# A change to a kernel

A Trainium2 kernel in raw Bass. Each change is traced through the code before it is run; then its result is given, and at the end why.

## The inputs

From the reference program:

~~~python
kernel_name = 'mk_rec_standalone_d1_rec_r8_c5f4e7'
~~~

The reference program's inputs, by name, type and shape:

~~~text
r_strength: float32 [1024, 4, 4]
r_x: float32 [1024, 256]
L0_rec_er_W1: float32 [256, 256]
L0_rec_er_b1: float32 [256]
L0_rec_er_g1: float32 [256]
L0_rec_er_be1: float32 [256]
L0_rec_er_W2: float32 [2048, 256]
L0_rec_er_b2: float32 [2048]
L0_rec_ei_W1: float32 [256, 256]
L0_rec_ei_b1: float32 [256]
L0_rec_ei_g1: float32 [256]
L0_rec_ei_be1: float32 [256]
L0_rec_ei_W2: float32 [2048, 256]
L0_rec_ei_b2: float32 [2048]
L0_rec_Wq_r: float32 [512, 512]
L0_rec_bq_r: float32 [512]
L0_rec_Wq_i: float32 [512, 512]
L0_rec_bq_i: float32 [512]
L0_rec_Wk_r: float32 [512, 512]
L0_rec_bk_r: float32 [512]
L0_rec_Wk_i: float32 [512, 512]
L0_rec_bk_i: float32 [512]
L0_rec_Wv_r: float32 [512, 512]
L0_rec_bv_r: float32 [512]
L0_rec_Wv_i: float32 [512, 512]
L0_rec_bv_i: float32 [512]
L0_rec_Wo_r: float32 [512, 512]
L0_rec_bo_r: float32 [512]
L0_rec_Wo_i: float32 [512, 512]
L0_rec_bo_i: float32 [512]
L0_rec_int_Wr: float32 [4, 512, 512]
L0_rec_int_Wi: float32 [4, 512, 512]
L0_rec_meas_Mr: float32 [512, 512]
L0_rec_meas_Mi: float32 [512, 512]
L0_rec_post_W: float32 [512, 512]
L0_rec_post_b: float32 [512]
L0_rec_post_g: float32 [512]
L0_rec_post_be: float32 [512]
~~~

## The kernel

This version passes the check below. Parts that the changes do not touch are left out, as marked.

~~~python
from contextlib import ExitStack
import concourse.bass as bass
from concourse import mybir
P = 128
BANK = 512
NB = 8
F32 = mybir.dt.float32
F32R = mybir.dt.float32r
ACT = mybir.ActivationFunctionType
ALU = mybir.AluOpType
AX_X = mybir.AxisListType.X
B, IN, HID, D, N, OUT, H = 1024, 256, 256, 512, 4, 512, 8
HD = D // H
TILES = B // P
KI = IN // P
KH = HID // P
KD = D // P
HC = P // HD
TQ = 256
NQ = B // TQ
G = TQ // 32
GH = G * HC
EPS_LN = 1e-5
EPS = 1e-8
RI = 2
class Ring:
    def __init__(self, readers):
        self.readers = readers
        self.per = {r: readers.count(r) for r in set(readers)}
    def nth(self, j):
        return self.readers[:j].count(self.readers[j])
    def bank(self, j):
        return j % NB
    def filled(self, j, it):
        return it * len(self.readers) + j + 1
    def before(self, j, it):
        if j >= NB:
            r = self.readers[j - NB]
            return r, it * self.per[r] + self.nth(j - NB) + 1 + self.per[r]
        last = max(k for k in range(len(self.readers)) if k % NB == j)
        r = self.readers[last]
        return r, it * self.per[r] + self.nth(last) + 1
def three(nc, out, lhs, rhs, first, last):
    (lh, ll), (rh, rl) = lhs, rhs
    nc.tensor.matmul(out, lh, rh, start=first, stop=False)
    nc.tensor.matmul(out, lh, rl, start=False, stop=False)
    return nc.tensor.matmul(out, ll, rh, start=False, stop=last)
# ... lines 48 to 53 stand in the diff
    with ExitStack() as ctx:
        E = ctx.enter_context
        sb = lambda name, shape, dt=F32: E(nc.sbuf_tensor(name, shape, dt))
        sem = lambda name: E(nc.semaphore(name))
        x_rows = sb("x_rows", [P, TILES, IN])
        xT = [sb(f"xT_{s}", [P, KI, B], F32R) for s in ("hi", "lo")]
        w1_rows = sb("w1_rows", [P, RI, KH, IN])
        w1T = [sb(f"w1T_{s}", [P, KI, RI, HID], F32R) for s in ("hi", "lo")]
        h = sb("h_rows", [P, TILES, RI, HID])
        w2f = sb("w2_rows", [P, RI, N * KD, HID])
        b1b = sb("b1_bcast", [P, RI, HID])
        g1b = sb("g1_bcast", [P, RI, HID])
        be1b = sb("be1_bcast", [P, RI, HID])
        brows = sb("bias_rows", [P, P])
        stats = sb("ln_stats", [P, TILES * RI, 6])
        mv = sb("ln_mean_var", [P, TILES * RI, 2])
        std = sb("ln_std", [P, TILES * RI])
        rstd = sb("ln_rstd", [P, TILES * RI])
        eps = sb("eps_ln", [P, 1])
        s_x, s_w1, s_w2, s_brow, s_vec = (sem(n) for n in ("x_in", "w1_in", "w2_in", "bias_rows_in", "ln_vectors_in"))
        s_id0, s_id, s_mask = sem("identity_zeroed"), sem("identity_ready"), sem("mask_ready")
        filled = sem("a_filled")
        freed = {"act": sem("a_freed_act"), "dve": sem("a_freed_dve")}
        s_hi = sem("a_hi_ready")
# ... lines 78 to 81 left out
        HJ = [(ri, k, q) for ri in range(RI) for k in range(KH) for q in range(TILES // 4)]
# ... lines 83 to 85 left out
        ring = Ring(["dve"] * (first_hT + len(HJ)))
        block = E(nc.Block())
        @block.sync
        def _(sp):
# ... lines 90 to 93 left out
            for v in bias_rows:
                n = v.shape[0] // P
                sp.dma_start(brows[row:row + n, :], v.rearrange("(r p) -> r p", p=P)).then_inc(s_brow, 16)
# ... lines 97 to 112 left out
        def _(pe):
            def take(j):
                if j >= NB:
                    pe.wait_ge(freed["dve"], j - NB + 1)
                return banks[ring.bank(j)]
            pe.wait_ge(s_id, 1)
            pe.wait_ge(s_x, 16)
            for j, (k, q) in enumerate(XJ):
                ps = take(j)
                for t in range(4):
                    mm = nc.tensor.transpose(ps[:, t * P:(t + 1) * P], x_rows[:, 4 * q + t, k * P:(k + 1) * P],
# ... lines 124 to 126 left out
            for ri in range(RI):
                ps = take(n_x + ri)
                for k in range(KI):
                    for m in range(KH):
                        mm = nc.tensor.transpose(ps[:, (k * KH + m) * P:(k * KH + m + 1) * P],
# ... lines 132 to 152 left out
        def _(act):
# ... lines 154 to 171 left out
            for j, (ri, k, q) in enumerate(HJ):
                jj = first_hT + j
# ... lines 174 to 177 left out
        def _(dve):
# ... lines 179 to 185 left out
            nc.vector.memset(const.eps[:], EPS).then_inc(s_eps, 1)
            for j, (k, q) in enumerate(XJ):
                dve.wait_ge(s_hi, j + 1)
                cols = slice(q * BANK, (q + 1) * BANK)
                nc.vector.tensor_tensor(xT[1][:, k, cols], banks[ring.bank(j)][:], f32(xT[0][:, k, cols]),
                                        ALU.subtract).then_inc(freed["dve"], 1)
            for ri in range(RI):
                dve.wait_ge(s_hi, n_x + ri + 1)
                nc.vector.tensor_tensor(w1T[1][:, :, ri, :],
                                        banks[ring.bank(n_x + ri)][:].rearrange("p (k f) -> p k f", k=KI),
                                        f32(w1T[0][:, :, ri, :]), ALU.subtract).then_inc(freed["dve"], 1)
            dve.wait_ge(filled, n_x + n_w1 + 1)
            nc.vector.tensor_copy(biasT[:], banks[ring.bank(n_x + n_w1)][:, 0:biasT.shape[1]]).then_inc(freed["dve"], 1)
# ... lines 199 to 201 left out
            for t in range(TILES):
                dve.wait_ge(filled, first_h + t + 1)
                link(nc.vector.tensor_tensor(h[:, t].rearrange("p r f -> p (r f)"), banks[ring.bank(first_h + t)][:],
                                             b1b[:].rearrange("p r f -> p (r f)"), ALU.add))
                nc.vector.bn_stats(stats[:, RI * t, :], h[:, t, 0]).then_inc(freed["dve"], 1)
# ... lines 207 to 212 left out
            for t in range(TILES):
                for ri in range(RI):
                    i = RI * t + ri
                    ins = nc.vector.tensor_scalar(h[:, t, ri], h[:, t, ri], mv[:, i, 0:1], rstd[:, i:i + 1],
                                                  ALU.subtract, ALU.mult)
                link(ins)
                link(nc.vector.tensor_tensor(h[:, t], h[:, t], g1b[:], ALU.mult))
                nc.vector.tensor_tensor(h[:, t], h[:, t], be1b[:], ALU.add).then_inc(s_ln, 1)
            for j, (ri, k, q) in enumerate(HJ):
                jj = first_hT + j
                dve.wait_ge(s_hi, n_x + n_w1 + j + 1)
                cols = slice(q * BANK, (q + 1) * BANK)
                nc.vector.tensor_tensor(hT[1][:, ri, k, cols], banks[ring.bank(jj)][:], f32(hT[0][:, ri, k, cols]),
                                        ALU.subtract).then_inc(freed["dve"], 1)
NP = 3
FOLD = NP * P
def stage_fold(nc, const, w2, banks, proj, biasT, bias_cols, c_dram):
    with ExitStack() as ctx:
# ... lines 231 to 344 stand in the diff
        sb = lambda name, shape, dt=F32: E(nc.sbuf_tensor(name, shape, dt))
        pair = lambda name, shape: [sb(f"{name}_{s}", shape, F32R) for s in ("hi", "lo")]
        sem = lambda name: E(nc.semaphore(name))
        SLOTS = 4
        KI_, KR_, NKI_ = 0, 1, 2
        fold_in = sb("fold_in", [P, SLOTS, KH * FOLD])
        fold = pair("fold", [P, RI, N, KH * FOLD])
        bias = sb("bias_chunk", [P, RI, NP, N])
        k_ = pair("k", [P, G, 3, P])
        q_ = pair("q", [P, RI, G, P])
        vT = sb("vT", [P, RI, G, P])
        v_ = pair("v", [P, G, HC, RI, HD])
        sq = sb("squares", [P, 2, GH // 2, 2, P])
        mag2 = sb("masked_mag2", [P, GH // 2, P])
        magc = sb("mag2", [P, GH, N])
        root = sb("magnitude", [P, GH, N])
        top = sb("row_max", [P, GH])
        dif = sb("minus_max", [P, GH, N])
        ex = sb("exps", [P, GH, N])
# ... lines 364 to 368 left out
        wT = pair("wT", [P, GH, P])
# ... lines 370 to 372 left out
        filled = sem("b_filled")
        freed = {"act": sem("b_freed_act"), "dve": sem("b_freed_dve")}
        s_hi, s_nki, s_sq = sem("b_hi_ready"), sem("minus_ki_ready"), sem("squares_ready")
        s_sum, s_msk = sem("mag2_summed"), sem("mag2_masked")
        s_mag, s_root, s_top, s_dif = sem("mag2_ready"), sem("magnitude_ready"), sem("max_ready"), sem("minus_max_ready")
        s_ex, s_den, s_rden, s_w, s_wt = (sem(n) for n in ("exps_ready", "exp_sum_ready", "inverse_ready", "weights_ready", "weights_turned_ready"))
        s_wthi, s_wtlo, s_wThi, s_wTlo = (sem(n) for n in ("weights_hi_ready", "weights_lo_ready", "wT_hi_ready", "wT_lo_ready"))
        s_out = sem("oT_stored")
        STEPS = KD * NQ
        VJ = [(ri, n) for ri in range(RI) for n in range(N)]
        KJ = [(ri, n) for ri in (1, 0) for n in range(N)]
        QJ = VJ
        OJ = [(h, gq) for h in range(HC) for gq in range(G // 4)]
        TJ = range(G // 2)
        SJ = range(GH // 2)
        kinds = (["act"] * len(VJ) + ["dve"] * len(KJ) + ["dve"] * len(QJ) + ["dve"] * len(OJ)
                 + ["dve"] * len(TJ) + ["act"] * len(SJ))
        ring = Ring(kinds)
        per, n_j = ring.per, len(kinds)
        j_k = len(VJ)
        j_q = j_k + len(KJ)
        j_o = j_q + len(QJ)
        j_t = j_o + len(OJ)
        j_s = j_t + len(TJ)
        n_hi = len(KJ) + len(QJ) + len(TJ)
        HB = GH // 4
        done = lambda j, it, r: (it + 1) * per[r] + ring.nth(j) + 1
        block = E(nc.Block())
        @block.sync
        def _(sp):
            def store(it):
# ... lines 404 to 416 stand in the diff
            sp.wait_ge(s_out, 16 * (STEPS + 2))
        @block.gpsimd
        def _(pool):
            def expand(it):
                pool.wait_ge(s_wtlo, it + 1)
                nc.gpsimd.tensor_tensor(wT[1][:].rearrange("p a (n t) -> p (a n) t", t=32),
                                        f32(wt_[1][:]).rearrange("p a n -> p (a n)").unsqueeze(2).to_broadcast([P, GH * N, 32]),
                                        const.mask[:].unsqueeze(1).to_broadcast([P, GH * N, 32]),
                                        ALU.mult).then_inc(s_wTlo, 1)
            with pool.Fori(0, KD) as c:
                with pool.Fori(0, NQ) as q:
                    it = c * NQ + q
                    expand(it)
                    pool.wait_ge(freed["dve"], done(j_k + N - 1, it, "dve"))
                    for s in range(2):
                        nc.gpsimd.tensor_tensor(k_[s][:, :, NKI_, :], const.zero[:].unsqueeze(2).to_broadcast([P, G, P]),
                                                f32(k_[s][:, :, KI_, :]), ALU.subtract).then_inc(s_nki, 1)
            expand(STEPS)
        @block.tensor
        def _(pe):
            def weighted_sum(it, j0, take):
                pe.wait_ge(s_wThi, it + 1)
                pe.wait_ge(s_wTlo, it + 1)
                for j, (h, gq) in enumerate(OJ):
                    ps = take(j0 + j)
                    for g4 in range(4):
# ... lines 443 to 445 left out
                        mm = three(nc, ps[:, g4 * P:(g4 + 1) * P], lhs, rhs, True, True)
                    mm.then_inc(filled, 1)
            with pe.Fori(0, KD) as c:
                with pe.Fori(0, NQ) as q:
                    it = c * NQ + q
                    toks = bass.ds(q * TQ, TQ)
                    def take(j):
                        r, v = ring.before(j, it)
                        pe.wait_ge(freed[r], v)
                        return banks[ring.bank(j)]
                    for j0, pr, jobs in ((0, 2, VJ), (j_k, 1, KJ), (j_q, 0, QJ)):
                        for j, (ri, n) in enumerate(jobs):
                            if pr == 2:
                                pe.wait_ge(s_flo, (c + 1) * len(VJ) + j + 1)
                            ps = take(j0 + j)
                            for kh in range(KH):
                                f0 = kh * FOLD + pr * P
                                mm = three(nc, ps[:, 0:TQ], [f[:, ri, n, f0:f0 + P] for f in fold],
                                           [x[:, ri, kh, toks] for x in hT], kh == 0, kh == KH - 1)
                            mm.then_inc(filled, 1)
                    weighted_sum(it, j_o, take)
                    pe.wait_ge(freed["act"], done(j_k - 1, it, "act"))
                    for j in TJ:
                        ps = take(j_t + j)
                        for g2 in range(2):
                            for ri in range(RI):
                                o = (ri * 2 + g2) * P
                                mm = nc.tensor.transpose(ps[:, o:o + P], vT[:, ri, 2 * j + g2, :], const.ident[:])
                        mm.then_inc(filled, 1)
                    pe.wait_ge(freed["dve"], done(j_o - 1, it, "dve"))
                    pe.wait_ge(s_nki, 2 * it + 2)
                    for j in SJ:
                        ps = take(j_s + j)
                        for x in range(2):
                            gh = 2 * j + x
                            h, g = gh // G, gh % G
                            rows = slice(h * HD, (h + 1) * HD)
                            out = ps[:, x * 2 * P:(x + 1) * 2 * P]
                            for ri, ks in ((0, slice(KR_, NKI_ + 1)), (1, slice(KI_, KR_ + 1))):
                                mm = three(nc, out, [t[rows, ri, g, :] for t in q_],
                                           [t[rows, g, ks, :].rearrange("p s f -> p (s f)") for t in k_],
                                           ri == 0, ri == 1)
                        mm.then_inc(filled, 1)
            pe.wait_ge(freed["act"], (STEPS + 1) * per["act"])
            weighted_sum(STEPS, 0, lambda j: banks[j])
        @block.scalar
        def _(act):
            nc.scalar.activation(const.scratch[:, 0:1], const.eps[:], ACT.Identity).then_inc(freed["act"], per["act"])
            def magnitudes(it):
                act.wait_ge(s_mag, 2 * it + 2)
                nc.scalar.activation(root[:], magc[:], ACT.Sqrt, bias=const.eps[:]).then_inc(s_root, 1)
# ... lines 497 to 534 stand in the diff
        def _(dve):
            nc.vector.memset(const.scratch[:, 1:2], 0.0).then_inc(freed["dve"], per["dve"])
            nc.vector.memset(const.scratch[:, 2:3], 0.0).then_inc(s_flo, len(VJ))
            nc.vector.memset(const.scratch[:, 3:4], 0.0).then_inc(s_out, 16)
            nc.vector.memset(f32(v_[0][:]), 0.0)
            nc.vector.memset(f32(v_[1][:]), 0.0)
            nc.vector.memset(magc[:], 0.0).then_inc(s_mag, 2)
            def softmax_a(it):
                dve.wait_ge(s_root, it + 1)
                nc.vector.tensor_reduce(top[:], root[:], AX_X, ALU.max).then_inc(s_top, 1)
                dve.wait_ge(s_top, it + 1)
                nc.vector.tensor_tensor(dif[:], root[:], top[:].unsqueeze(2).to_broadcast([P, GH, N]),
                                        ALU.subtract).then_inc(s_dif, 1)
            def softmax_b(it):
                dve.wait_ge(s_ex, it + 1)
                nc.vector.tensor_reduce(den[:], ex[:], AX_X, ALU.add).then_inc(s_den, 1)
                dve.wait_ge(s_den, it + 1)
                nc.vector.reciprocal(rden[:], den[:]).then_inc(s_rden, 1)
                dve.wait_ge(s_rden, it + 1)
                nc.vector.tensor_tensor(w[:], ex[:], rden[:].unsqueeze(2).to_broadcast([P, GH, N]),
                                        ALU.mult).then_inc(s_w, 1)
                dve.wait_ge(s_w, it + 1)
                for n in range(N):
                    for m in range(N):
                        ins = nc.vector.tensor_copy(wt[m * 32:(m + 1) * 32, :, n], w[n * 32:(n + 1) * 32, :, m])
                        ins.then_inc(s_wt, 1)
                dve.wait_ge(s_wt, N * N * (it + 1))
                nc.vector.tensor_copy(wt_[0][:], wt[:]).then_inc(s_wthi, 1)
                dve.wait_ge(s_wthi, it + 1)
                nc.vector.tensor_tensor(wt_[1][:], wt[:], f32(wt_[0][:]), ALU.subtract).then_inc(s_wtlo, 1)
                nc.vector.tensor_tensor(wT[0][:].rearrange("p a (n t) -> p (a n) t", t=32),
                                        f32(wt_[0][:]).rearrange("p a n -> p (a n)").unsqueeze(2).to_broadcast([P, GH * N, 32]),
                                        const.mask[:].unsqueeze(1).to_broadcast([P, GH * N, 32]),
                                        ALU.mult).then_inc(s_wThi, 1)
            def outputs(j0, fill):
                for j, (h, gq) in enumerate(OJ):
                    dve.wait_ge(filled, fill + j + 1)
# ... lines 572 to 621 stand in the diff
        sb = lambda name, shape, dt=F32: E(nc.sbuf_tensor(name, shape, dt))
        pair = lambda name, shape: [sb(f"{name}_{s}", shape, F32R) for s in ("hi", "lo")]
        sem = lambda name: E(nc.semaphore(name))
        TT = TQ // P
        rows = sb("int_rows", [P, 3, KD, D])
        woT = pair("woT", [P, RI, KD, D])
        wT = pair("intT", [P, 3, KD, D])
        o_in = sb("out_in", [P, RI, KD, TQ])
        o_ = pair("out", [P, RI, KD, TQ])
        a_f = sb("attn_f", [P, 2, 3, KD, TQ])
        a_ = pair("attn", [P, 3, KD, TQ])
        k1 = sb("k1", [P, TT, D])
        z = sb("z_out", [P, TT, RI, D])
        s_wo, s_int, s_oin = sem("wo_in"), sem("int_in"), sem("out_in_ready")
        s_sums = sem("int_sums_ready")
        s_tf, s_thi, s_tlo = sem("turn_filled"), sem("turn_hi"), sem("turn_lo")
# ... lines 638 to 643 left out
        TJ = [(w, m) for w in range(3) for m in range(KD)]
        AJ = [(ri, m) for ri in range(RI) for m in range(KD)]
        ZB = 2
        n_t, n_a, n_z = len(TJ), len(AJ), 3 * TT
# ... lines 648 to 654 left out
        def _(sp):
            def load_out(n, q):
                for ri in range(RI):
                    for hh in range(HC):
                        src = o_view[q, :, ri * HD:(ri + 1) * HD, hh, bass.ds(n, 1), :].rearrange("c p a t -> p (a c) t")
                        sp.dma_start(o_in[hh * HD:(hh + 1) * HD, ri], src).then_inc(s_oin, 16)
            def store(n, q):
                wait_apart(sp, s_z, RI * TT * (n * NQ + q + 1))
                sp.dma_start(z_view[bass.ds(n, 1), q].rearrange("a p k f -> (a p) k f"),
                             z[:].rearrange("p k r d -> p k (r d)")).then_inc(s_st, 16)
# ... lines 665 to 694 left out
        def _(pe):
            def turns(jobs, j0):
                for j, (w, m) in enumerate(jobs):
                    ps = banks[ZB + j % 6]
                    at_least(pe, s_tlo, j0 + j - 5)
                    for k in range(KD):
                        mm = nc.tensor.transpose(ps[:, k * P:(k + 1) * P], rows[:, w, m, k * P:(k + 1) * P],
                                                 const.ident[:])
                    mm.then_inc(s_tf, 1)
# ... lines 704 to 746 left out
            def turns(jobs, j0, dst):
                for j, (w, m) in enumerate(jobs):
                    act.wait_ge(s_tf, j0 + j + 1)
                    nc.scalar.activation(dst[0][:, w, :, m * P:(m + 1) * P],
                                         banks[ZB + j % 6][:].rearrange("p (k f) -> p k f", k=KD),
                                         ACT.Identity).then_inc(s_thi, 1)
# ... lines 753 to 791 left out
            def turns(jobs, j0, dst):
                for j, (w, m) in enumerate(jobs):
                    dve.wait_ge(s_thi, j0 + j + 1)
                    cols = slice(m * P, (m + 1) * P)
                    nc.vector.tensor_tensor(dst[1][:, w, :, cols], banks[ZB + j % 6][:].rearrange("p (k f) -> p k f", k=KD),
                                            f32(dst[0][:, w, :, cols]), ALU.subtract).then_inc(s_tlo, 1)
# ... lines 798 to 833 left out
def stage_measure(nc, const, banks, strength, meas_r, meas_i, post_w, post_vectors, z_dram, y_dram, out):
# ... lines 835 to 841 left out
    with ExitStack() as ctx:
        E = ctx.enter_context
        sb = lambda name, shape, dt=F32: E(nc.sbuf_tensor(name, shape, dt))
        pair = lambda name, shape: [sb(f"{name}_{s}", shape, F32R) for s in ("hi", "lo")]
        sem = lambda name: E(nc.semaphore(name))
# ... lines 847 to 849 left out
        sq = sb("z_squares", [P, N, RI, D])
# ... lines 851 to 878 left out
        TJ = [(w, m) for w in range(3) for m in range(KD)]
# ... lines 880 to 882 left out
        s_tf, s_thi, s_tlo = sem("d_turn_filled"), sem("d_turn_hi"), sem("d_turn_lo")
# ... lines 884 to 893 left out
        s_out, s_gelu = sem("out_stored"), sem("gelu_ready")
        B_SUP, B_M, B_AMP, B_Y, B_N = 0, 2, 4, 5, 6
# ... lines 896 to 898 left out
            def load(t):
                sp.dma_start(z[:, t % ZBUF], z_dram[:, t * P:(t + 1) * P].rearrange("n p r d -> p n r d")).then_inc(s_zin[t % ZBUF], 16)
# ... lines 901 to 1100 left out
            def turns():
                for j, (w, m) in enumerate(TJ):
                    act.wait_ge(s_tf, j + 1)
                    nc.scalar.activation(w_dst[w][0][:, :, m * P:(m + 1) * P],
                                         banks[j % NB][:].rearrange("p (k f) -> p k f", k=KD), ACT.Identity).then_inc(s_thi, 1)
# ... lines 1106 to 1247 left out
def program(nc, t, out):
# ... lines 1249 to 1256 left out
    with ExitStack() as ctx:
        E = ctx.enter_context
# ... lines 1259 to 1261 left out
            eps = E(nc.sbuf_tensor("eps", [P, 1], F32))
            zero = E(nc.sbuf_tensor("zero", [P, 1], F32))
            scratch = E(nc.sbuf_tensor("scratch", [P, 8], F32))
        banks = [E(nc.psum_tensor(f"bank_{i}", [P, BANK], F32)) for i in range(NB)]
        biasT = E(nc.sbuf_tensor("biasT", [P, n_bias], F32))
        bias_cols = E(nc.sbuf_tensor("bias_cols", [P, KD, RI * NP, N], F32))
        with ExitStack() as attention:
            hT = [attention.enter_context(nc.sbuf_tensor(f"hT_{s}", [P, RI, KH, B], F32R)) for s in ("hi", "lo")]
            with ExitStack() as folding:
                w2 = [folding.enter_context(nc.sbuf_tensor(f"w2_{s}", [P, RI, N * KD, HID], F32R)) for s in ("hi", "lo")]
# ... lines 1272 to 1294 left out
~~~

## The check

Each version is built for the chip and then run in the instruction-level simulator with its race detector on. The run must end, and the outputs must be finite and agree with the reference within bounds. A version can fail by a data race, a semaphore race, a deadlock, NaN or inf, wrong values, a read of memory that it has not written, or a refusal by the build. The simulator fills memory that was never written with NaN and refuses most reads of bytes that still belong to an earlier tile. The race detector takes semaphore waits and drains, with what follows from them, as order. Queue order serves between TensorE's matmuls and transposes, except in the row-tile case below; on another engine it does not order a compute instruction's write after an earlier compute instruction's read, whatever the distance. It also counts as data races, when nothing orders them, two engines on one PSUM bank and 32-partition quadrant, reads included; two matmuls from different row tiles of one tiling mode into one bank and quadrant; and two Pool instructions in which different Q7 cores both read or both write the same 16 partitions, the cores being counted from each operand's start partition. A wait on an engine's compute instruction covers its earlier compute instructions. Most reads of SBUF or PSUM bytes last written under another tensor's name are refused, padding included.

## Change 1, to the kernel above

~~~diff
--- before.py
+++ after.py
@@ -48,6 +48,9 @@
 def wait_apart(eng, sem, count):
     eng.wait_ge(sem, 1)
     eng.wait_ge(sem, count)
+def at_least(eng, sem, count):
+    if not isinstance(count, int) or count > 0:
+        eng.wait_ge(sem, count)
 def f32(ap):
     return ap.bitcast(F32)
 def stage_encode(nc, const, hT, w2, banks, x, w1, b1, g1, be1, W2, bias_rows, biasT):
@@ -231,114 +234,143 @@
         E = ctx.enter_context
         sb = lambda name, shape, dt=F32: E(nc.sbuf_tensor(name, shape, dt))
         sem = lambda name: E(nc.semaphore(name))
-        rows = sb("proj_rows", [P, RI * NP, D])
+        rows = sb("proj_rows", [P, RI, NP, D])
         wT = [sb(f"projT_{s}", [P, RI, KD, FOLD], F32R) for s in ("hi", "lo")]
         b2T = [sb(f"b2T_{s}", [P, RI * N * KD], F32R) for s in ("hi", "lo")]
-        stage = sb("fold_out", [P, RI, N * KH, FOLD])
-        s_rows = sem("proj_rows_in")
-        s_stored = [sem(f"folded_stored_{ri}") for ri in range(RI)]
-        filled = sem("f_filled")
-        freed = {"act": sem("f_freed_act"), "dve": sem("f_freed_dve")}
-        s_hi, s_b2, s_b2hi = sem("f_hi_ready"), sem("b2_split"), sem("b2_hi_ready")
-        n_t = RI * NP
-        FJ = [(ri, n, kh) for ri in range(RI) for n in range(N) for kh in range(KH)]
-        ring = Ring(["dve"] * (n_t + 1) + ["act"] * len(FJ))
-        n_j = len(ring.readers)
-        per = ring.per
-        def load(sp, c):
-            for i in range(n_t):
-                sp.dma_start(rows[:, i, :], proj[i // NP][i % NP][bass.ds(c * P, P), :]).then_inc(s_rows, 16)
+        b2_rows = sb("folded_bias_rows", [N, KD, RI, FOLD])
+        STAGES = 2
+        stage = sb("fold_out", [P, STAGES, KH, FOLD])
+        s_rows = [sem(f"proj_rows_in_{ri}") for ri in range(RI)]
+        s_stored = [sem(f"folded_stored_{i}") for i in range(STAGES)]
+        s_tf, s_thi, s_tlo = sem("proj_turn_filled"), sem("proj_hi"), sem("proj_lo")
+        s_ff, s_fout = sem("fold_filled"), sem("fold_out_ready")
+        s_b2hi, s_b2 = sem("b2_hi_ready"), sem("b2_split")
+        s_bf, s_brow, s_bT = sem("folded_bias_filled"), sem("folded_bias_rows_ready"), sem("folded_bias_turned")
+        FJ = [(n, kh) for n in range(N) for kh in range(KH)]
+        n_f = len(FJ)
+        TB, BB, FB, NFB = 0, 3, 4, 4
+        turns_before = lambda ri, c: (2 * c + ri) * NP
+        folds_before = lambda ri, c: (2 * c + ri) * n_f
         block = E(nc.Block())
         @block.sync
         def _(sp):
-            def store(c):
-                half = N * KH
-                for ri in range(RI):
-                    wait_apart(sp, freed["act"], (c + 1) * per["act"] + (ri + 1) * half)
-                    sp.dma_start(c_dram[bass.ds(c, 1), :, ri].rearrange("a p k f -> (a p) k f"),
-                                 stage[:, ri]).then_inc(s_stored[ri], 16)
-            load(sp, 0)
+            def load(ri, c):
+                if not isinstance(c, int) or c > 0:
+                    wait_apart(sp, s_tf, turns_before(ri, c) - (RI - 1) * NP)
+                for i in range(NP):
+                    sp.dma_start(rows[:, ri, i, :], proj[ri][i][bass.ds(c * P, P), :]).then_inc(s_rows[ri], 16)
+            def stores(ri, c):
+                for n in range(N):
+                    wait_apart(sp, s_fout, NFB + folds_before(ri, c) + (n + 1) * KH)
+                    sp.dma_start(c_dram[bass.ds(c, 1), :, ri, n * KH:(n + 1) * KH].rearrange("a p k f -> (a p) (k f)"),
+                                 stage[:, n % STAGES].rearrange("p k f -> p (k f)")).then_inc(s_stored[n % STAGES], 16)
+            load(0, 0)
+            load(1, 0)
             with sp.Fori(0, KD - 1) as c:
-                wait_apart(sp, filled, ring.filled(n_t - 1, c))
-                load(sp, c + 1)
-                store(c)
-            store(KD - 1)
-            for ri in range(RI):
-                sp.wait_ge(s_stored[ri], 16 * (KD + 1))
+                load(0, c + 1)
+                stores(0, c)
+                load(1, c + 1)
+                stores(1, c)
+            stores(0, KD - 1)
+            stores(1, KD - 1)
+            for s in s_stored:
+                sp.wait_ge(s, 16 * (KD * RI * N // STAGES + 1))
         @block.tensor
         def _(pe):
-            with pe.Fori(0, KD) as c:
-                def take(j):
-                    r, v = ring.before(j, c)
-                    pe.wait_ge(freed[r], v)
-                    return banks[ring.bank(j)]
-                pe.wait_ge(s_rows, (c + 1) * 16 * n_t)
-                for i in range(n_t):
-                    ps = take(i)
+            def turns(ri, c):
+                pe.wait_ge(s_rows[ri], (c + 1) * 16 * NP)
+                for i in range(NP):
+                    at_least(pe, s_tlo, turns_before(ri, c) - NP + i + 1)
                     for k in range(KD):
-                        mm = nc.tensor.transpose(ps[:, k * P:(k + 1) * P], rows[:, i, k * P:(k + 1) * P],
+                        mm = nc.tensor.transpose(banks[TB + i][:, k * P:(k + 1) * P], rows[:, ri, i, k * P:(k + 1) * P],
                                                  const.ident[:])
-                    mm.then_inc(filled, 1)
-                ps = take(n_t)
-                pe.wait_ge(s_b2, 1)
-                pe.wait_ge(freed["dve"], c * per["dve"] + per["dve"] + n_t)
-                for i in range(n_t):
-                    ri, pr = i // NP, i % NP
+                    mm.then_inc(s_tf, 1)
+            def folds(ri, c):
+                pe.wait_ge(s_tlo, turns_before(ri, c) + NP)
+                for j, (n, kh) in enumerate(FJ):
+                    pe.wait_ge(s_fout, folds_before(ri, c) + j + 1)
                     for k in range(KD):
-                        cols = slice(ri * N * KD + k, (ri + 1) * N * KD, KD)
-                        mm = three(nc, ps[:, i * N:(i + 1) * N],
-                                   [w[:, ri, k, pr * P:(pr + 1) * P] for w in wT], [b[:, cols] for b in b2T],
-                                   k == 0, k == KD - 1)
-                mm.then_inc(filled, 1)
-                for j, (ri, n, kh) in enumerate(FJ):
-                    ps = take(n_t + 1 + j)
-                    for k in range(KD):
-                        mm = three(nc, ps[:, 0:FOLD],
+                        mm = three(nc, banks[FB + j % NFB][:, 0:FOLD],
                                    [w[:, ri, n * KD + k, kh * P:(kh + 1) * P] for w in w2],
                                    [w[:, ri, k] for w in wT], k == 0, k == KD - 1)
-                    mm.then_inc(filled, 1)
-        def out_slot(j):
-            ri, n, kh = FJ[j]
-            return ri, stage[:, ri, n * KH + kh, :]
+                    mm.then_inc(s_ff, 1)
+                at_least(pe, s_brow, 2 * c + ri)
+                for k in range(KD):
+                    cols = slice(ri * N * KD + k, (ri + 1) * N * KD, KD)
+                    mm = three(nc, banks[BB][0:N, 0:FOLD], [b[:, cols] for b in b2T], [w[:, ri, k] for w in wT],
+                               k == 0, k == KD - 1)
+                mm.then_inc(s_bf, 1)
+            turns(0, 0)
+            pe.wait_ge(s_b2, 1)
+            with pe.Fori(0, KD - 1) as c:
+                turns(1, c)
+                folds(0, c)
+                turns(0, c + 1)
+                folds(1, c)
+            turns(1, KD - 1)
+            folds(0, KD - 1)
+            folds(1, KD - 1)
+            pe.wait_ge(s_brow, RI * KD)
+            for c in range(KD):
+                for i in range(RI * NP):
+                    ri, pr = i // NP, i % NP
+                    mm = nc.tensor.transpose(banks[TB][:, (c * RI * NP + i) * N:(c * RI * NP + i + 1) * N],
+                                             b2_rows[:, c, ri, pr * P:(pr + 1) * P], const.ident[0:N, 0:N])
+            mm.then_inc(s_bT, 1)
         @block.scalar
         def _(act):
             nc.scalar.activation(b2T[0][:], biasT[:, 0:RI * N * KD], ACT.Identity).then_inc(s_b2hi, 1)
-            nc.scalar.activation(const.scratch[:, 0:1], const.eps[:], ACT.Identity).then_inc(freed["act"], per["act"])
-            with act.Fori(0, KD) as c:
-                for i in range(n_t):
-                    ri, pr = i // NP, i % NP
-                    act.wait_ge(filled, ring.filled(i, c))
+            nc.scalar.activation(const.scratch[:, 0:1], const.eps[:], ACT.Identity).then_inc(s_fout, NFB)
+            def turns(ri, c):
+                for i in range(NP):
+                    act.wait_ge(s_tf, turns_before(ri, c) + i + 1)
                     if i == 0:
-                        act.wait_ge(freed["dve"], (c + 1) * per["dve"])
-                    nc.scalar.activation(wT[0][:, ri, :, pr * P:(pr + 1) * P],
-                                         banks[ring.bank(i)][:].rearrange("p (k f) -> p k f", k=KD),
-                                         ACT.Identity).then_inc(s_hi, 1)
-                for j, (ri, n, kh) in enumerate(FJ):
-                    jj = n_t + 1 + j
-                    if n == 0 and kh == 0:
-                        act.wait_ge(s_stored[ri], (c + 1) * 16)
-                    act.wait_ge(filled, ring.filled(jj, c))
-                    nc.scalar.activation(stage[:, ri, n * KH + kh, :], banks[ring.bank(jj)][:, 0:FOLD],
-                                         ACT.Identity).then_inc(freed["act"], 1)
+                        at_least(act, s_bf, 2 * c + ri - 1)
+                    nc.scalar.activation(wT[0][:, ri, :, i * P:(i + 1) * P],
+                                         banks[TB + i][:].rearrange("p (k f) -> p k f", k=KD), ACT.Identity).then_inc(s_thi, 1)
+            def folds(ri, c):
+                for j, (n, kh) in enumerate(FJ):
+                    if kh == 0:
+                        act.wait_ge(s_stored[n % STAGES], 16 * ((2 * c + ri) * N // STAGES + n // STAGES + 1))
+                    act.wait_ge(s_ff, folds_before(ri, c) + j + 1)
+                    nc.scalar.activation(stage[:, n % STAGES, kh, :], banks[FB + j % NFB][:, 0:FOLD],
+                                         ACT.Identity).then_inc(s_fout, 1)
+                act.wait_ge(s_bf, 2 * c + ri + 1)
+                nc.scalar.activation(b2_rows[:, bass.ds(c, 1), ri].rearrange("n a f -> n (a f)"), banks[BB][0:N, 0:FOLD],
+                                     ACT.Identity).then_inc(s_brow, 1)
+            turns(0, 0)
+            with act.Fori(0, KD - 1) as c:
+                turns(1, c)
+                folds(0, c)
+                turns(0, c + 1)
+                folds(1, c)
+            turns(1, KD - 1)
+            folds(0, KD - 1)
+            folds(1, KD - 1)
         @block.vector
         def _(dve):
             dve.wait_ge(s_b2hi, 1)
             nc.vector.tensor_tensor(b2T[1][:], biasT[:, 0:RI * N * KD], f32(b2T[0][:]), ALU.subtract).then_inc(s_b2, 1)
-            nc.vector.memset(const.scratch[:, 1:2], 0.0).then_inc(freed["dve"], per["dve"])
-            for ri in range(RI):
-                nc.vector.memset(const.scratch[:, 2 + ri:3 + ri], 0.0).then_inc(s_stored[ri], 16)
-            with dve.Fori(0, KD) as c:
-                for i in range(n_t):
-                    ri, pr = i // NP, i % NP
-                    dve.wait_ge(s_hi, c * n_t + i + 1)
-                    cols = slice(pr * P, (pr + 1) * P)
-                    nc.vector.tensor_tensor(wT[1][:, ri, :, cols], banks[ring.bank(i)][:].rearrange("p (k f) -> p k f", k=KD),
-                                            f32(wT[0][:, ri, :, cols]), ALU.subtract).then_inc(freed["dve"], 1)
-                dve.wait_ge(filled, ring.filled(n_t, c))
-                own = biasT[:, RI * N * KD:RI * N * KD + n_t * KD].rearrange("p (i c) -> p i c", c=KD)[:, :, bass.ds(c, 1)]
-                nc.vector.tensor_tensor(bias_cols[:, bass.ds(c, 1)].rearrange("p a i n -> p (a i) n"),
-                                        banks[ring.bank(n_t)][:, 0:n_t * N].rearrange("p (i n) -> p i n", n=N),
-                                        own.to_broadcast([P, n_t, N]), ALU.add).then_inc(freed["dve"], 1)
+            for i in range(STAGES):
+                nc.vector.memset(const.scratch[:, 2 + i:3 + i], 0.0).then_inc(s_stored[i], 16)
+            def turns(ri, c):
+                for i in range(NP):
+                    dve.wait_ge(s_thi, turns_before(ri, c) + i + 1)
+                    cols = slice(i * P, (i + 1) * P)
+                    nc.vector.tensor_tensor(wT[1][:, ri, :, cols], banks[TB + i][:].rearrange("p (k f) -> p k f", k=KD),
+                                            f32(wT[0][:, ri, :, cols]), ALU.subtract).then_inc(s_tlo, 1)
+            turns(0, 0)
+            with dve.Fori(0, KD - 1) as c:
+                turns(1, c)
+                turns(0, c + 1)
+            turns(1, KD - 1)
+            dve.wait_ge(s_bT, 1)
+            n_i = RI * NP
+            own = biasT[:, RI * N * KD:RI * N * KD + n_i * KD].rearrange("p (i c) -> p i c", c=KD)
+            for c in range(KD):
+                nc.vector.tensor_tensor(bias_cols[:, c], banks[TB][:, c * n_i * N:(c + 1) * n_i * N]
+                                        .rearrange("p (i n) -> p i n", n=N),
+                                        own[:, :, c:c + 1].to_broadcast([P, n_i, N]), ALU.add)
 def stage_attend(nc, const, hT, banks, bias_cols, c_dram, o_dram):
     with ExitStack() as ctx:
         E = ctx.enter_context
@@ -404,13 +436,19 @@
                 wait_apart(sp, freed["dve"], done(j_t - 1, it, "dve"))
                 sp.dma_start(o_dram[bass.ds(it, 1)].rearrange("a p h n t -> (a p) (h n t)"),
                              oT[:].rearrange("p h n t -> p (h n t)")).then_inc(s_out, 16)
-            with sp.Fori(0, KD) as c:
+            def load(c):
                 for i, (ri, n) in enumerate(VJ):
                     wait_apart(sp, s_flo, (c + 1) * len(VJ) + i + 1 - SLOTS)
                     sp.dma_start(fold_in[:, i % SLOTS], c_dram[bass.ds(c, 1), :, ri, KH * n:KH * n + KH, :]
                                  .rearrange("a p k f -> (a p) (k f)")).then_inc(s_in[i % SLOTS], 16)
-                with sp.Fori(0, NQ) as q:
+            load(0)
+            with sp.Fori(0, KD - 1) as c:
+                with sp.Fori(0, NQ - 1) as q:
                     store(c * NQ + q)
+                load(c + 1)
+                store(c * NQ + NQ - 1)
+            with sp.Fori(0, NQ) as q:
+                store((KD - 1) * NQ + q)
             sp.wait_ge(freed["dve"], (STEPS + 1) * per["dve"] + len(OJ))
             sp.dma_start(o_dram[STEPS].rearrange("p h n t -> p (h n t)"),
                          oT[:].rearrange("p h n t -> p (h n t)")).then_inc(s_out, 16)
@@ -497,38 +535,47 @@
             def exponentials(it):
                 act.wait_ge(s_dif, it + 1)
                 nc.scalar.activation(ex[:], dif[:], ACT.Exp, scale=float(HD) ** -0.5).then_inc(s_ex, 1)
-            with act.Fori(0, KD) as c:
+            def split_weights(c):
                 for i, (ri, n) in enumerate(VJ):
                     act.wait_ge(s_in[i % SLOTS], (c * (len(VJ) // SLOTS) + i // SLOTS + 1) * 16)
                     nc.scalar.activation(fold[0][:, ri, n], fold_in[:, i % SLOTS], ACT.Identity).then_inc(s_fhi, 1)
+            def step(c, q, last):
+                it = c * NQ + q
                 act.wait_ge(s_bias, c + 1)
-                with act.Fori(0, NQ) as q:
-                    it = c * NQ + q
-                    for j, (ri, n) in enumerate(VJ):
-                        if j == 2:
-                            magnitudes(it)
-                        if j == 4:
-                            exponentials(it)
-                        act.wait_ge(filled, ring.filled(j, it))
-                        nc.scalar.activation(vT[:, ri, :, n * 32:(n + 1) * 32],
-                                             banks[ring.bank(j)][:, 0:TQ].rearrange("p (g t) -> p g t", t=32),
-                                             ACT.Identity, bias=bias[:, ri, 2, n:n + 1]).then_inc(freed["act"], 1)
-                    for j0, pr, jobs in ((j_k, 1, KJ), (j_q, 0, QJ)):
-                        for j, (ri, n) in enumerate(jobs):
-                            act.wait_ge(filled, ring.filled(j0 + j, it))
-                            dst = k_[0][:, :, 1 - ri, :] if pr == 1 else q_[0][:, ri]
-                            nc.scalar.activation(dst[:, :, n * 32:(n + 1) * 32],
-                                                 banks[ring.bank(j0 + j)][:, 0:TQ].rearrange("p (g t) -> p g t", t=32),
-                                                 ACT.Identity, bias=bias[:, ri, pr, n:n + 1]).then_inc(s_hi, 1)
-                    for j in TJ:
-                        act.wait_ge(filled, ring.filled(j_t + j, it))
-                        nc.scalar.activation(v_[0][:, 2 * j:2 * j + 2].rearrange("p g h r d -> p r (g h) d"),
-                                             banks[ring.bank(j_t + j)][:].rearrange("p (r a d) -> p r a d", r=RI, d=HD),
-                                             ACT.Identity).then_inc(s_hi, 1)
-                    for j in SJ:
-                        act.wait_ge(filled, ring.filled(j_s + j, it))
-                        nc.scalar.activation(sq[:, j // HB, 2 * (j % HB):2 * (j % HB) + 2].rearrange("p a r f -> p (a r f)"),
-                                             banks[ring.bank(j_s + j)][:], ACT.Square).then_inc(freed["act"], 1)
+                for j, (ri, n) in enumerate(VJ):
+                    if j == 2:
+                        magnitudes(it)
+                    if j == 4:
+                        exponentials(it)
+                    act.wait_ge(filled, ring.filled(j, it))
+                    nc.scalar.activation(vT[:, ri, :, n * 32:(n + 1) * 32],
+                                         banks[ring.bank(j)][:, 0:TQ].rearrange("p (g t) -> p g t", t=32),
+                                         ACT.Identity, bias=bias[:, ri, 2, n:n + 1]).then_inc(freed["act"], 1)
+                for j0, pr, jobs in ((j_k, 1, KJ), (j_q, 0, QJ)):
+                    for j, (ri, n) in enumerate(jobs):
+                        act.wait_ge(filled, ring.filled(j0 + j, it))
+                        dst = k_[0][:, :, 1 - ri, :] if pr == 1 else q_[0][:, ri]
+                        nc.scalar.activation(dst[:, :, n * 32:(n + 1) * 32],
+                                             banks[ring.bank(j0 + j)][:, 0:TQ].rearrange("p (g t) -> p g t", t=32),
+                                             ACT.Identity, bias=bias[:, ri, pr, n:n + 1]).then_inc(s_hi, 1)
+                if last:
+                    split_weights(c + 1)
+                for j in TJ:
+                    act.wait_ge(filled, ring.filled(j_t + j, it))
+                    nc.scalar.activation(v_[0][:, 2 * j:2 * j + 2].rearrange("p g h r d -> p r (g h) d"),
+                                         banks[ring.bank(j_t + j)][:].rearrange("p (r a d) -> p r a d", r=RI, d=HD),
+                                         ACT.Identity).then_inc(s_hi, 1)
+                for j in SJ:
+                    act.wait_ge(filled, ring.filled(j_s + j, it))
+                    nc.scalar.activation(sq[:, j // HB, 2 * (j % HB):2 * (j % HB) + 2].rearrange("p a r f -> p (a r f)"),
+                                         banks[ring.bank(j_s + j)][:], ACT.Square).then_inc(freed["act"], 1)
+            split_weights(0)
+            with act.Fori(0, KD - 1) as c:
+                with act.Fori(0, NQ - 1) as q:
+                    step(c, q, False)
+                step(c, NQ - 1, True)
+            with act.Fori(0, NQ) as q:
+                step(KD - 1, q, False)
             magnitudes(STEPS)
             exponentials(STEPS)
         @block.vector
@@ -572,50 +619,57 @@
                     nc.vector.tensor_copy(oT[:, h, :, gq * BANK // N:(gq + 1) * BANK // N].rearrange("p n (g t) -> p g n t", t=32),
                                           banks[(j0 + j) % NB][:].rearrange("p (g n t) -> p g n t", n=N, t=32)
                                           ).then_inc(freed["dve"], 1)
-            with dve.Fori(0, KD) as c:
+            def split_weights(c):
                 nc.vector.tensor_copy(bias[:].rearrange("p r a n -> p (r a) n"),
                                       bias_cols[:, bass.ds(c, 1)].rearrange("p a i n -> p (a i) n")).then_inc(s_bias, 1)
                 for i, (ri, n) in enumerate(VJ):
                     dve.wait_ge(s_fhi, c * len(VJ) + i + 1)
                     nc.vector.tensor_tensor(fold[1][:, ri, n], fold_in[:, i % SLOTS], f32(fold[0][:, ri, n]),
                                             ALU.subtract).then_inc(s_flo, 1)
-                with dve.Fori(0, NQ) as q:
-                    it = c * NQ + q
-                    softmax_a(it)
-                    softmax_b(it)
-                    for i, (j0, pr, jobs) in enumerate(((j_k, 1, KJ), (j_q, 0, QJ))):
-                        for j, (ri, n) in enumerate(jobs):
-                            dve.wait_ge(s_hi, it * n_hi + i * len(KJ) + j + 1)
-                            cols = slice(n * 32, (n + 1) * 32)
-                            hi, lo = [k_[s][:, :, 1 - ri, cols] if pr == 1 else q_[s][:, ri, :, cols] for s in range(2)]
-                            nc.vector.scalar_tensor_tensor(out=lo, in0=banks[ring.bank(j0 + j)][:, 0:TQ].rearrange("p (g t) -> p g t", t=32),
-                                                           scalar=bias[:, ri, pr, n:n + 1], in1=f32(hi),
-                                                           op0=ALU.add, op1=ALU.subtract).then_inc(freed["dve"], 1)
-                    dve.wait_ge(s_out, (it + 1) * 16)
-                    outputs(j_o, it * n_j + j_o)
-                    for j in TJ:
-                        dve.wait_ge(s_hi, it * n_hi + len(KJ) + len(QJ) + j + 1)
-                        hi, lo = [v_[s][:, 2 * j:2 * j + 2].rearrange("p g h r d -> p r (g h) d") for s in range(2)]
-                        nc.vector.tensor_tensor(lo, banks[ring.bank(j_t + j)][:].rearrange("p (r a d) -> p r a d", r=RI, d=HD),
-                                                f32(hi), ALU.subtract).then_inc(freed["dve"], 1)
-                    for b in range(2):
-                        dve.wait_ge(freed["act"], done(j_s + (b + 1) * HB - 1, it, "act"))
-                        dve.wait_ge(s_mag, 2 * it + b + 2)
-                        nc.vector.tensor_tensor(mag2[:], sq[:, b, :, 0, :], sq[:, b, :, 1, :], ALU.add).then_inc(s_sum, 1)
-                        dve.wait_ge(s_sum, 2 * it + b + 1)
-                        m2 = mag2[:].rearrange("p a (n t) -> p (a n) t", t=32)
-                        nc.vector.tensor_tensor(m2, m2, const.mask[:].unsqueeze(1).to_broadcast([P, GH * N // 2, 32]),
-                                                ALU.mult).then_inc(s_msk, 1)
-                        dve.wait_ge(s_msk, 2 * it + b + 1)
-                        nc.vector.tensor_reduce(magc[:, b * GH // 2:(b + 1) * GH // 2].rearrange("p a n -> p (a n)"),
-                                                m2, AX_X, ALU.add).then_inc(s_mag, 1)
+            def step(c, q, last):
+                it = c * NQ + q
+                softmax_a(it)
+                softmax_b(it)
+                for i, (j0, pr, jobs) in enumerate(((j_k, 1, KJ), (j_q, 0, QJ))):
+                    for j, (ri, n) in enumerate(jobs):
+                        dve.wait_ge(s_hi, it * n_hi + i * len(KJ) + j + 1)
+                        cols = slice(n * 32, (n + 1) * 32)
+                        hi, lo = [k_[s][:, :, 1 - ri, cols] if pr == 1 else q_[s][:, ri, :, cols] for s in range(2)]
+                        nc.vector.scalar_tensor_tensor(out=lo, in0=banks[ring.bank(j0 + j)][:, 0:TQ].rearrange("p (g t) -> p g t", t=32),
+                                                       scalar=bias[:, ri, pr, n:n + 1], in1=f32(hi),
+                                                       op0=ALU.add, op1=ALU.subtract).then_inc(freed["dve"], 1)
+                if last:
+                    dve.wait_ge(freed["dve"], done(j_o - 1, it, "dve"))
+                    split_weights(c + 1)
+                dve.wait_ge(s_out, (it + 1) * 16)
+                outputs(j_o, it * n_j + j_o)
+                for j in TJ:
+                    dve.wait_ge(s_hi, it * n_hi + len(KJ) + len(QJ) + j + 1)
+                    hi, lo = [v_[s][:, 2 * j:2 * j + 2].rearrange("p g h r d -> p r (g h) d") for s in range(2)]
+                    nc.vector.tensor_tensor(lo, banks[ring.bank(j_t + j)][:].rearrange("p (r a d) -> p r a d", r=RI, d=HD),
+                                            f32(hi), ALU.subtract).then_inc(freed["dve"], 1)
+                for b in range(2):
+                    dve.wait_ge(freed["act"], done(j_s + (b + 1) * HB - 1, it, "act"))
+                    dve.wait_ge(s_mag, 2 * it + b + 2)
+                    nc.vector.tensor_tensor(mag2[:], sq[:, b, :, 0, :], sq[:, b, :, 1, :], ALU.add).then_inc(s_sum, 1)
+                    dve.wait_ge(s_sum, 2 * it + b + 1)
+                    m2 = mag2[:].rearrange("p a (n t) -> p (a n) t", t=32)
+                    nc.vector.tensor_tensor(m2, m2, const.mask[:].unsqueeze(1).to_broadcast([P, GH * N // 2, 32]),
+                                            ALU.mult).then_inc(s_msk, 1)
+                    dve.wait_ge(s_msk, 2 * it + b + 1)
+                    nc.vector.tensor_reduce(magc[:, b * GH // 2:(b + 1) * GH // 2].rearrange("p a n -> p (a n)"),
+                                            m2, AX_X, ALU.add).then_inc(s_mag, 1)
+            split_weights(0)
+            with dve.Fori(0, KD - 1) as c:
+                with dve.Fori(0, NQ - 1) as q:
+                    step(c, q, False)
+                step(c, NQ - 1, True)
+            with dve.Fori(0, NQ) as q:
+                step(KD - 1, q, False)
             softmax_a(STEPS)
             softmax_b(STEPS)
             dve.wait_ge(s_out, (STEPS + 1) * 16)
             outputs(0, STEPS * n_j)
-def at_least(eng, sem, count):
-    if not isinstance(count, int) or count > 0:
-        eng.wait_ge(sem, count)
 def stage_interact(nc, const, banks, wo, int_r, int_i, bo_cols, o_dram, z_dram):
     with ExitStack() as ctx:
         E = ctx.enter_context
~~~

### Trace

1. Hunks in order.
- H1: `at_least` moves to the top; it drops a wait only for an int count <= 0.
- H2: `stage_fold` rewritten. `rows` [P,RI,NP,D], new `b2_rows` [N,KD,RI,FOLD], `stage` [P,2,KH,FOLD]. New semaphores `s_rows[ri]`, `s_stored[i]`, `s_tf`, `s_thi`, `s_tlo`, `s_ff`, `s_fout`, `s_bf`, `s_brow`, `s_bT`. Banks 0-2 turns, 3 bias, 4-7 folds.
- H3: attend SP: `load(c + 1)` comes before the last store of `c`; `fold_in`, `s_in`, `s_flo`.
- H4: attend ACT: `split_weights(c + 1)` inside the last step; `fold[0]`, `s_fhi`, `s_bias`.
- H5: attend DVE: the same move; `bias`, `fold[1]`, new wait on `freed["dve"]`.

2. Fold numbering. KD=4, NP=3, n_f=8, KH=2; job u=2c+ri runs 0..7. PE and ACT order: T0, T1, F0, T2, F1, ..., T7, F6, F7. DVE: T0..T7.

3. `rows`. `load(ri, c)` waits `s_tf >= 3u-3`, that is turns 0..u-2 done. Is u-2 the last reader of `rows[:, ri]`? Yes: u=2 waits 3 (T0), u=7 waits 18 (T5). PE waits `s_rows[ri] >= (c+1)*48`, the full count of three DMAs, and the next three need that same turn finished.

4. Banks 0-2. PE waits `s_tlo >= 3u-3+i+1`: DVE's read of bank i in u-1, which followed ACT's through `s_thi`. For T0 the counts -2, -1, 0 are ints and dropped. u=1, i=0 gives 1; u=7, i=2 gives 21. All are reachable.

5. `wT`. Can ACT overwrite `wT[0][:, ri]` under F(u-2)? `at_least(act, s_bf, 2 * c + ri - 1)` asks for u-1 bias groups, so F(u-2) has ended, its bias matmul being last. DVE's write of `wT[1]` follows through `s_thi`. DVE's older read of `wT[0]` in T(u-2) precedes F(u-2) by `s_tlo >= 3u'+3`. The Trainium skill (TensorE: Matmul & The Clock Gate) states that matmuls complete in program order.

6. Banks 4-7. `s_fout` is preset to 4; PE waits 8u+j+1, so real reads up to index 8u+j-4, the previous user of bank 4+j%4. First job: 1 <= 4. Last job: 64 = 4+60.

7. `stage`. Use number of slot s=n%2 is m=2u+n//2. ACT waits `16*(2u+n//2+1)`: preset plus m stores. SP stores after `s_fout >= 4+8u+2(n+1)`. The final wait is 16*(32//2+1)=272 = preset + 16 stores. One DMA per semaphore is in flight. The preset is a DVE memset on scratch columns 2, 3; ACT writes column 0.

8. Cycle in fold? SP order: L0, L1, L2, S0, L3, S1, ..., L7, S5, S6, S7. L2 needs T0; S0 needs F0, which needs T1 (L1). T2 needs L2, issued before S0. L3 needs T1 only. F1 needs S0 and, for n>=2, S1, which sits behind L3. No wait points forward.

9. Bank 3 and `b2_rows`. PE waits `s_brow >= u` before rewriting, ACT waits `s_bf >= u+1`. Stationary is [128,4] float32r with step KD; the output is `banks[BB][0:N, 0:FOLD]`, 384 columns on 4 partitions, within one bank, starting at partition 0, `start` on k=0. The Trainium skill (PSUM — Partial Sum Buffer) notes that float32r matmuls force the full column group and still clear only written quadrants; it gives no rule on a 4-column float32r output, so the build's view stays an open risk. All eight (c, ri) rows are written before `pe.wait_ge(s_brow, 8)`.

10. Final transposes. Input [4,128] at partition 0, identity [0:4,0:4], output [128,4] at columns (6c+i)*4, up to 96, bank 0. Was bank 0 last read? F7 waits `s_tlo >= 24`. Each transpose overwrites its own columns; DVE reads after `s_bT`. These K=4 writes all use row tile 0, and bank 0's earlier full-array writes completed behind semaphores. Values: row n, column (pr,p) = sum of b2[ri,n,d]*W[p,d]; turned it is [p,n], index i=ri*3+pr, plus `own[:, i, c]`, as the old block formed. The last DVE adds carry no increment; the block end orders them before attend, and that code is not printed.

11. Space. Per partition: `stage` shrinks from 24576 to 6144 B, `b2_rows` adds 12288 B; net smaller.

12. Attend SP. `load(c)` waits `s_flo >= 8(c+1)+i-3`, preset 8. For `load(1)`, i=0..3 needs 13..16, the end of split 0; i=4..7 needs 17..20, DVE's split 1 inside step 3. SP then blocks until step 3's middle. Does DVE need a later store first? Its split precedes `dve.wait_ge(s_out, (it+1)*16)` = 64 = preset + stores 0..2, all issued before `load(1)`. Store 3 is needed only in step 4.

13. `fold[0]` overwrite. ACT's `split_weights(c+1)` follows `act.wait_ge(filled, ring.filled(j_q+7, it))`, so every V, K, Q matmul of step 4c+3 has completed; no later job in the step reads `fold`. DVE's old read of `fold[0]` in split c precedes those matmuls via `s_flo`. `fold[1]` follows through `s_fhi`. PE in step 4(c+1) waits `s_flo >= 8(c+2)+j+1`, reached by split c+1.

14. Cycle inside step 3. ACT split i=4 needs the DMA, which needs DVE split i=0, which needs `s_fhi` 9 (done) and DVE's K/Q reads, which need ACT's earlier `s_hi`. `softmax_a/b` need magnitudes and exponentials, earlier in ACT's step. PE meanwhile waits on O and T banks that DVE frees after its split. The chain unwinds.

15. `bias` overwrite. n_j=8+8+8+4+4+8, per dve=24; j_o=24, `nth(23)`=15, `done(23, 3)` = 96+16 = 112: DVE's own Q reads of `bias` are complete. ACT's reads? The last Q activation precedes DVE through `s_hi`, and a wait on it covers the earlier V activations. T and S activations take no bias. ACT reads the new `bias` after `s_bias >= c+1`, now repeated each step. DVE's own read after the copy: step 4's K wait on `s_hi` follows ACT's `s_bias` wait. Increment c+2 follows ACT's wait for c+1 through `s_hi`.

16. `fold_in` slot reuse. DMA i waits for DVE's read of i-4, which follows ACT's by `s_fhi`. `s_in` counts (2c+i//4+1)*16 are unchanged; c=3, i=7 gives 128. Splits number 1+3=4 on both engines; steps 3*4+4=16=STEPS; stores 16 plus the tail give 16*(16+2) with the preset.

17. Dynamic zero waits: in the loops `s_bf >= 2c` and `s_brow >= 2c` are 0 at c=0 and are met at once.

18. Weighing. No unordered pair, count mismatch or cycle appeared. The riskiest new access is DVE's rewrite of `bias` and the rewrite of `fold` mid-step, closed by `dve.wait_ge(freed["dve"], done(j_o - 1, it, "dve"))` and ACT's `filled` wait on the last Q job. Remaining risk lies in the build's handling of the 4-column float32r stationary and the 4-row transpose, and in register use from the unrolled steps. The version is expected to pass.

Verdict before the run: it passes the check (chance of passing: 66 in 100).

### Result

The version passed the check.

## Why change 1 passed

A near version failed with a data race:

~~~text
RaceCondition: Single-core race (core 0)
WRITE(bias_chunk) without proper synchronization with prior op READ(bias_chunk) which is DVE instruction #333, but this WRITE is only synchronized with DVE instructions through #332.
[cut]
~~~

From that version to this one:

~~~diff
--- before.py
+++ after.py
@@ -640,4 +640,5 @@
                                                        op0=ALU.add, op1=ALU.subtract).then_inc(freed["dve"], 1)
                 if last:
+                    dve.wait_ge(freed["dve"], done(j_o - 1, it, "dve"))
                     split_weights(c + 1)
                 dve.wait_ge(s_out, (it + 1) * 16)
~~~

The change moves `split_weights(c + 1)` into the last step of each `c` but the last in `stage_attend`. On VectorE its first instruction is the `tensor_copy` into `bias[:]`, and it now stands directly behind the eight Q `scalar_tensor_tensor` instructions, which read `scalar=bias[:, ri, pr, n:n + 1]`. The rule comes from the check: outside TensorE, queue order does not order a compute instruction's write after an earlier compute instruction's read.

`dve.wait_ge(freed["dve"], done(j_o - 1, it, "dve"))` supplies that order. With `per["dve"]` = 24, `j_o` = 24 and `ring.nth(23)` = 15, step `it` = 3 waits for 4*24+15+1 = 112, the increment of the last Q read. ScalarE's bias reads are already covered by VectorE's `s_hi` wait on the last Q activation.

The near version lacks only this line. Its message shows `WRITE(bias_chunk)` ordered with DVE instructions through #332 but not with the DVE read #333, which the waits identify as a Q `scalar_tensor_tensor` read of step 3: the eight K reads are already covered, because VectorE's `s_hi` wait on the last Q activation follows TensorE's `take` for that job, which waits on `freed["dve"]` for the last K read. Before the change the copy sat at the head of the `c` loop, behind `dve.wait_ge(s_msk, ...)`, a wait on a later VectorE instruction that covered those reads. The behaviour of the near version on a chip is not run.

The trace in hindsight. Step 15 decided it: `done(23, 3)` = 112 recounts, and step 18 named that wait as the closing line; the near version's race confirms it.

Step 9 left open the build's handling of the 4-column float32r stationary, and step 18 added the 4-row transposes and register use; the pass settles these for the build and the simulator, not for the chip. Step 10 rested on unprinted code for the order between the last `bias_cols` adds and `stage_attend`; the race detector accepted it.

To carry over. When a buffer refill is moved earlier on VectorE or ScalarE, list that same engine's last reads of the buffer, pointer scalars included, and check that a wait that covers the last reader (on its own semaphore count, or one from which its completion follows, such as a wait on a later compute instruction of that engine) or an explicit drain stands before the write.
